# A change to a kernel

A Trainium2 kernel in raw Bass. Each change is traced through the code before it is run; then its result is given, and at the end why.

## The inputs

From the reference program:

~~~python
kernel_name = 'mk_gnn_preln_d4_gnn_r32_fa12d4'
~~~

The reference program's inputs, by name, type and shape:

~~~text
x: float32 [3125, 128]
src: int32 [100000]
dst: int32 [100000]
edge_attr_64: float32 [100000, 64]
edge_type_4: int32 [100000]
edge_weight: float32 [100000]
edge_weight1: float32 [100000, 1]
node_vec1: float32 [3125, 1]
L1_gnn_W: float32 [128, 128]
L1_gnn_att_src: float32 [8, 16]
L1_gnn_att_dst: float32 [8, 16]
L1_gnn_bias: float32 [128]
L2_gnn_W1: float32 [4, 128, 128]
L2_gnn_b1: float32 [128]
L2_gnn_W2: float32 [4, 128, 128]
L2_gnn_b2: float32 [128]
L2_gnn_W3: float32 [4, 128, 128]
L2_gnn_b3: float32 [128]
L3_gnn_Wq: float32 [128, 128]
L3_gnn_bq: float32 [128]
L3_gnn_Wk: float32 [128, 128]
L3_gnn_bk: float32 [128]
L3_gnn_Wv: float32 [128, 128]
L3_gnn_bv: float32 [128]
L3_gnn_We: float32 [64, 8]
L3_gnn_be: float32 [8]
L3_gnn_Wc1: float32 [1, 32]
L3_gnn_bc1: float32 [32]
L3_gnn_Wc2: float32 [32, 8]
L3_gnn_bc2: float32 [8]
L3_gnn_Wd1: float32 [1, 16]
L3_gnn_bd1: float32 [16]
L3_gnn_Wd2: float32 [16, 8]
L3_gnn_bd2: float32 [8]
L3_gnn_Wo: float32 [128, 128]
L3_gnn_bo: float32 [128]
L3_gnn_gamma: float32 [128]
L3_gnn_beta: float32 [128]
~~~

## The kernel

This version passes the check below. Parts that the changes do not touch are left out, as marked.

~~~python
import concourse.bass as bass
from concourse import mybir
from contextlib import ExitStack
F32 = mybir.dt.float32
I32 = mybir.dt.int32
BF16 = mybir.dt.bfloat16
ALU = mybir.AluOpType
ACT = mybir.ActivationFunctionType
AXX = mybir.AxisListType.X
P = 128
N = 3125
D = 128
W = -(-N // P)
NP = W * P
E = 100000
SB = 8
EC = -(-E // (P * 16)) * 16
TE = -(-E // P)
TILE_COLS = -(-TE // P) * P
PAD_DST = 16383
SEND = 7
SENDS = EC // SEND
HEADS = 8
C = D // HEADS
CH = 16
TILES_MIN = -(-E // P) + W
G = 4
R = 4
PSUM_BANK = 512
TG = -(-TILES_MIN // CH)
while (TG * CH) % (R * G) or TG % 3:
    TG += 1
T = TG * CH
SLOTS = T * P
# ... lines 35 to 41 stand in the diff
TT = HT + T
BLOCK = TYPES * P
SHARES = 2 * KD
SPENT = 30
BIG = 1e38
EPS = 1e-5
THETA = (0.5, 0.3, 0.2, 0.1)
class Chain:
    def __init__(self, engine, sem):
        self.engine, self.sem, self.n = engine, sem, 0
    def __call__(self, instruction):
        instruction.then_inc(self.sem, 1)
        self.n += 1
        self.engine.wait_ge(self.sem, self.n)
class Core:
    def __init__(self, nc):
        self.nc, self.held, self.spent = nc, [], []
    def sb(self, ctx, name, shape, dt=F32):
        return ctx.enter_context(self.nc.sbuf_tensor(name, shape, dt))
    def sem(self, name):
        handle = self.nc.alloc_semaphore(name=name)
        self.held[-1].append(handle)
        return handle
    def pool_dma_sems(self, name, places=R):
        return [self.nc.alloc_semaphore(name=f"{name}{h}") for h in range(places)]
def own_semaphores(stage):
    def run(k, *args, **kwargs):
        k.held.append([])
        stage(k, *args, **kwargs)
        k.spent += k.held.pop()
        if len(k.spent) >= SPENT:
            with k.nc.Block() as block:
                @block.gpsimd
                def _(pool):
                    for handle in k.spent:
                        pool.sem_clear(handle)
            for handle in k.spent:
                k.nc.release_semaphore(handle)
            k.spent = []
    return run
def in_one_block(k, *stages):
    with k.nc.Block() as block:
        engines = {"sync": block.sync, "gpsimd": block.gpsimd, "vector": block.vector,
                   "scalar": block.scalar, "tensor": block.tensor}
        for name in engines:
            bodies = [stage[name] for stage in stages if name in stage]
            if bodies:
                @engines[name]
                def _(engine):
                    for body in bodies:
                        body(engine)
def bc(ap, shape):
    return ap.to_broadcast(shape)
def windows_of(packed):
    return [packed // W ** g % W for g in range(G - 1)] + [packed // W ** (G - 1)]
def rows_in(ap):
    return ap.rearrange("(w p) c -> p w c", p=P)
@own_semaphores
def setup(k, io):
    nc = k.nc
    s_load, s_io, s_v = k.sem("x_loaded"), k.sem("iotas_made"), k.sem("setup_steps")
    s_id, s_ones = k.sem("identity_made"), k.sem("ones_made")
    with nc.Block() as block:
        @block.sync
        def _(sp):
            full = N // P
            sp.wait_ge(s_v, 1)
            sp.dma_start(k.x[:, 0:full, :], rows_in(io["x"][0:full * P, :])).then_inc(s_load, 16)
            sp.dma_start(k.x[0:N - full * P, full, :], io["x"][full * P:N, :]).then_inc(s_load, 16)
            sp.wait_ge(s_load, 32)
        @block.gpsimd
        def _(pool):
            pool.iota(k.iota[:, :], [[1, P]], base=0, channel_multiplier=0,
                      allow_small_or_imprecise_dtypes=True).then_inc(s_io, 1)
            pool.iota(k.pid[:, :], [[1, 1]], base=0, channel_multiplier=1,
                      allow_small_or_imprecise_dtypes=True).then_inc(s_io, 1)
        @block.vector
        def _(v):
            v.memset(k.x[:, :, :], 0.0).then_inc(s_v, 1)
            v.memset(k.ones[:, :], 1.0).then_inc(s_ones, 1)
# ... lines 122 to 254 left out
def pair_places(k, ctx, key, node_dst, tmp, heavy, light_key, room, room_free):
# ... lines 256 to 264 left out
    def ranks(v, step, hit, rank, posf):
# ... lines 266 to 297 left out
        levels = [(b + 1, CAPS[b] - (CAPS[b + 1] if b + 1 < KD else 0)) for b in range(KD)]
# ... lines 299 to 650 left out
def sort_and_count(k, io, edges, tiles, unsorted):
# ... lines 652 to 654 left out
    with ExitStack() as ctx:
# ... lines 656 to 674 left out
        first_i = k.sb(ctx, "first_tile", [1, W - KD + 1], I32)
        behind_i = k.sb(ctx, "behind_tile", [1, W - KD], I32)
# ... lines 677 to 709 left out
        def overflow(v, step):
            far, key_near, count = rec[:, :, 3], typ[:, :], pick[:, 0:W]
            step(v.tensor_scalar(key_near, far, KD * P - 0.5, 1000.0, ALU.is_gt, ALU.mult))
# ... lines 713 to 729 left out
        def one_hots(v, n, t, b):
# ... lines 731 to 735 left out
            v.tensor_scalar(hot_dst[:, bass.ds(place, 1), :].rearrange("p a c -> p (a c)"),
                            iota[:, bass.ds(b * P + KD * P, P)], shifted[:, 1, bass.ds(t, 1)], None, ALU.is_equal)\
                .then_inc(s_hot, 1)
        def vector(v):
# ... lines 740 to 764 left out
            step(v.tensor_copy(near_i[:, :], k.first_dst[0:1, KD:KD + 1]))
            step(v.tensor_scalar(first_i[:, :], k.first_dst[0:1, KD:W + 1], k.first_dst[0:1, KD:KD + 1], None,
                                 ALU.subtract))
            step(v.tensor_scalar(behind_i[:, :], first_i[:, 1:W - KD + 1], 1.0, None, ALU.add))
# ... lines 769 to 776 left out
            with v.Fori(0, W - KD) as b:
# ... lines 778 to 787 left out
        def scalar(act):
# ... lines 789 to 794 left out
            with act.Fori(0, W - KD) as b:
# ... lines 796 to 799 left out
                act.copy(k.deg[:, bass.ds(b + KD, 1)], k.ps[B - 1][:, banks[-1][2]:banks[-1][2] + 1]).then_inc(s_row, 1)
# ... lines 801 to 808 left out
        def tensor(pe):
# ... lines 810 to 837 left out
            with pe.Fori(0, W - KD) as b:
# ... lines 839 to 860 left out
        def sync(sp):
            attr["sync"](sp)
            sp.sem_inc(s_out, 16)
            with sp.Fori(0, W - KD) as b:
                sp.wait_ge(s_crow, (b + 2) * B)
                sp.nop(nofuse=True)
                sp.dma_start(k.counts[:, :, bass.ds(b * P + KD * P, P)].rearrange("w p d -> p w d"), crow[:, :, :])\
                    .then_inc(s_out, 16)
            sp.wait_ge(s_out, 16 * (W - KD) + 16)
# ... lines 870 to 1185 left out
                        pe.wait_ge(s_kept, w - K + 1)
                    pe.matmul(k.ps[2 + w % K][:, 0:cols], src_t[:, g % 2, u, :], weights, start=True, stop=True)\
                        .then_inc(s_mm, 1)
        def sync(sp):
            for windows in groups:
                sp.wait_ge(s_kept, windows[-1] + 1)
                to, what = store(windows[0], windows[-1] + 1)
                sp.dma_start(to, what).then_inc(s_out, 16)
            sp.wait_ge(s_out, 16 * len(groups))
        stage = {"scalar": scalar, "vector": vector, "tensor": tensor}
        if store is not None:
            stage["sync"] = sync
        in_one_block(k, stage)
@own_semaphores
def vector_steps(k, tag, steps, loads=(), stores=()):
    nc = k.nc
    s_ld, s_v, s_st = k.sem(f"{tag}_loads"), k.sem(f"{tag}_v"), k.sem(f"{tag}_stores")
    done = {}
    with nc.Block() as block:
        @block.vector
        def _(v):
            step = Chain(v, s_v)
            if loads:
                v.wait_ge(s_ld, 16 * len(loads))
            if steps is not None:
                steps(v, step)
            done["n"] = step.n
        @block.sync
        def _(sp):
            for dst, src in loads:
                sp.dma_start(dst, src).then_inc(s_ld, 16)
            if stores and steps is not None:
                sp.wait_ge(s_v, done["n"])
            for dst, src in stores:
                sp.dma_start(dst, src).then_inc(s_st, 16)
            if stores:
                sp.wait_ge(s_st, 16 * len(stores))
@own_semaphores
def split(k, tag, src, parts):
    with ExitStack() as ctx:
        rest = k.sb(ctx, f"{tag}_rest", [P, W, src.shape[2]])
        def steps(v, step):
            step(v.tensor_copy(parts[:, :, 0, :], src[:, :, :]))
            step(v.tensor_tensor(rest[:, :, :], src[:, :, :], parts[:, :, 0, :], ALU.subtract))
            step(v.tensor_copy(parts[:, :, 1, :], rest[:, :, :]))
            step(v.tensor_tensor(rest[:, :, :], rest[:, :, :], parts[:, :, 1, :], ALU.subtract))
            step(v.tensor_copy(parts[:, :, 2, :], rest[:, :, :]))
        vector_steps(k, f"{tag}_split", steps)
def loc_rows(k, ctx):
    C7 = -(-T // P)
    turned = k.sb(ctx, "loc_turned", [P, C7, P], BF16)
    beyond = k.sb(ctx, "loc_beyond", [R * G, P], BF16)
    s_tr, s_kept, s_set, s_st = (k.sem(f"loc_{name}") for name in ("turned", "kept", "beyond_set", "stored"))
    per = PSUM_BANK // P
    halves = [range(c, min(c + per, C7)) for c in range(0, C7, per)]
    wide = lambda c: min(P, T - c * P)
    def tensor(pe):
        for n, blocks in enumerate(halves):
            if n > 0:
                pe.wait_ge(s_kept, len(halves[n - 1]) * n)
            for c in blocks:
                ins = pe.transpose(k.ps[7][0:wide(c), (c - blocks[0]) * P:(c - blocks[0] + 1) * P],
                                   k.loc[:, c * P:c * P + wide(c)], k.ident[:, :])
            ins.then_inc(s_tr, 1)
    def scalar(act):
        for n, blocks in enumerate(halves):
            act.wait_ge(s_tr, n + 1)
            for c in blocks:
                act.copy(turned[0:wide(c), c, :], k.ps[7][0:wide(c), (c - blocks[0]) * P:(c - blocks[0] + 1) * P])\
                    .then_inc(s_kept, 1)
    def vector(v):
        v.memset(beyond[:, :], -1.0).then_inc(s_set, 1)
    def sync(sp):
        sp.wait_ge(s_kept, C7)
        whole = T // P
        sp.dma_start(k.loc_rows[0:whole * P, :].rearrange("(c q) e -> q c e", q=P), turned[:, 0:whole, :])\
            .then_inc(s_st, 16)
        sp.dma_start(k.loc_rows[whole * P:T, :], turned[0:T - whole * P, whole, :]).then_inc(s_st, 16)
        sp.wait_ge(s_set, 1)
        sp.dma_start(k.loc_rows[T:T + R * G, :], beyond[:, :]).then_inc(s_st, 16)
# ... lines 1266 to 1272 stand in the diff
        self.near = k.sb(ctx, "pair_staged", [P, 2, S, RS])
        self.hot_w = k.sb(ctx, "pair_hot_weight", [P, self.PLACES, BLOCK])
        self.hot_d = k.sb(ctx, "pair_hot_dst", [P, self.PLACES, P])
        self.block_of = k.sb(ctx, "pair_block", [P, 2, KD, BLOCK])
        self.s_near, self.s_hot, self.s_used, self.s_kept = (
            k.sem(f"pair_{name}") for name in ("staged", "hot", "summed", "kept"))
        self.s_st = [k.sem(f"pair_stored{q}") for q in range(2)]
    def part(self, p):
        return range(p * S // self.PARTS, (p + 1) * S // self.PARTS)
    def window(self, j):
        return next(b for b in range(KD) if j < self.first[b + 1])
    def bank(self, b):
        return self.k.ps[2 + b % self.RING][:, 0:BLOCK]
    def one_hots(self, v, a, q, p):
        if p == 0:
            v.wait_ge(self.s_near, a + 1)
        for j in self.part(p):
            place = (q * S + j) % self.PLACES
            v.wait_ge(self.s_used, a * S + (j + 1))
            v.nop(nofuse=True)
            v.tensor_scalar(self.hot_w[:, place, :], self.wide[:, :], self.near[:, q, j, 1:2],
                            self.near[:, q, j, 2:3], ALU.is_equal, ALU.mult).then_inc(self.s_hot, 1)
            v.tensor_scalar(self.hot_d[:, place, :], self.k.iota[:, :], self.near[:, q, j, 3:4], None,
                            ALU.is_equal).then_inc(self.s_hot, 1)
    def sums(self, pe, a, q, p):
        for j in self.part(p):
            b, place = self.window(j), (q * S + j) % self.PLACES
            if j == self.first[b]:
                pe.wait_ge(self.s_kept, a * KD + (b + 1))
            pe.wait_ge(self.s_hot, a * (2 * S) + (2 * j + 2))
            pe.nop(nofuse=True)
            pe.matmul(self.bank(b), self.hot_d[:, place, :], self.hot_w[:, place, :], start=j == self.first[b],
                      stop=j + 1 == self.first[b + 1]).then_inc(self.s_used, 1)
    def stage(self, act, a, q):
        self.near_copy(act, self.edge[:, bass.ds(a * S, S), :], q)
    def near_copy(self, act, what, q):
        act.copy(self.near[:, q, :, :], what).then_inc(self.s_near, 1)
    def keep(self, act, a, q, p, i):
        if p == 0:
            act.wait_ge(self.s_st[q], i * 16 + 16)
        for j in self.part(p):
            b = self.window(j)
            if j + 1 == self.first[b + 1]:
                act.wait_ge(self.s_used, a * S + (self.PLACES + j + 1))
                act.nop(nofuse=True)
                act.copy(self.block_of[:, q, b, :], self.bank(b)).then_inc(self.s_kept, 1)
    def store(self, sp, a, q):
        sp.wait_ge(self.s_kept, a * KD + (self.RING + KD))
        sp.nop(nofuse=True)
        sp.dma_start(self.k.pairs[:, :, bass.ds(a, 1), :].rearrange("b p a c -> p b (a c)"),
                     self.block_of[:, q, :, :]).then_inc(self.s_st[q], 16)
def pair_keys(v, step, k, edge, wide, ctx):
    typ = k.sb(ctx, "pair_type", [P, W * S])
    for t in range(TYPES):
        step(v.tensor_scalar(wide[:, t * P:(t + 1) * P], k.iota[:, :], float(t * P), None, ALU.add))
    step(v.scalar_tensor_tensor(typ[:, :], edge[:, :, 3], -float(TYPES), edge[:, :, 0], ALU.mult, ALU.add))
    step(v.scalar_tensor_tensor(edge[:, :, 1], typ[:, :], float(P), edge[:, :, 1], ALU.mult, ALU.add))
    by_src = edge[:, :, :].rearrange("p (a s) r -> p a s r", s=S)
    step(v.scalar_tensor_tensor(by_src[:, :, :, 1], bc(k.iota[:, 0:W].unsqueeze(2), [P, W, S]), -float(P),
                                by_src[:, :, :, 1], ALU.mult, ALU.add))
    at = 0
    for b in range(KD):
        if b > 0:
            step(v.tensor_scalar(by_src[:, :, at:at + CAPS[b], 3], by_src[:, :, at:at + CAPS[b], 3], -float(b * P),
                                 None, ALU.add))
        at += CAPS[b]
@own_semaphores
def edge_rows(k, tag, table_src, cols_src, by_dst, cols_dst, consume, keep_rows=None, pick=None, beside=None):
    steps = T // (R * G)
    AHEAD = R - 1
    with ExitStack() as ctx:
        a = k.sb(ctx, f"{tag}_by_src", [P, R, G, cols_src])
        st = k.sb(ctx, f"{tag}_st", [P, R, G], I32)
        loc = k.sb(ctx, f"{tag}_loc", [P, R, G * P], BF16)
        hot_t = k.sb(ctx, f"{tag}_hot_t", [P, R, G, P], BF16)
        pairs = beside(ctx) if beside is not None else None
        s_hot, s_mm, s_done = (k.sem(f"{tag}_{name}") for name in ("hot", "by_dst_made", "consumed"))
        s_st, s_loc, s_kept = ([k.sem(f"{tag}_{name}{r}") for r in range(R)] for name in ("staged", "loc_loaded", "kept"))
        s_row = k.pool_dma_sems(f"{tag}_gathered")
        if G * cols_dst <= PSUM_BANK:
# ... lines 1353 to 1355 left out
        def over_groups(engine, body):
# ... lines 1357 to 1361 left out
            per, half = PairBlocks.STEPS, W // 2
# ... lines 1363 to 1368 left out
            for i in range(half * 2 * per, steps):
                for r in range(R):
                    p = (i - half * 2 * per) * R + r
                    body(i * R + r, r, i, (W - 1, 0, p, half, False) if p < PairBlocks.PARTS else None)
# ... lines 1373 to 1424 left out
        def tensor(pe):
            pe.sem_inc(s_mm, 1)
            if pairs is not None:
                pe.sem_inc(pairs.s_used, pairs.PLACES)
                pe.sem_inc(pairs.s_kept, pairs.RING)
# ... lines 1430 to 1444 left out
        def sync(sp):
# ... lines 1446 to 1464 left out
            else:
                for s in pairs.s_st:
                    sp.sem_inc(s, 16)
                per = PairBlocks.STEPS
# ... lines 1469 to 1653 left out
def count_product(k, tag, rows, acc, before=(), after=()):
# ... lines 1655 to 1700 left out
def near_counts(k):
    COLS, OVER = KD * P, 4
    first = [sum(CAPS[:b]) for b in range(KD + 1)]
    window = [b for b in range(KD) for _ in range(CAPS[b])]
    banks = [(c, c * PSUM_BANK, min(PSUM_BANK, COLS - c * PSUM_BANK)) for c in range(-(-COLS // PSUM_BANK))]
    B = len(banks)
    with ExitStack() as ctx:
# ... lines 1708 to 1742 left out
        def vector(v):
# ... lines 1744 to 1752 left out
            for b in range(KD):
# ... lines 1754 to 1778 left out
            v.tensor_copy(k.deg[:, 0:KD], k.ps[6][:, 0:KD]).then_inc(s_deg, 1)
# ... lines 1780 to 1789 left out
        def tensor(pe):
# ... lines 1791 to 1818 left out
            for b in range(KD):
# ... lines 1820 to 1982 left out
def layer_relational(k, io):
# ... lines 1984 to 1987 left out
    RING = 6
    groups = [range(w, min(w + U, W)) for w in range(0, W, U)]
    STEPS = KD * len(groups)
    SUPERS = T // (R * G)
    slots = list(range(len(groups) - 1, STEPS - len(groups)))
    after = [slots[n * len(slots) // SHARES] for n in range(SHARES)]
    table = nc.dram_tensor("l2_table", [NP, TYPES * D], F32).ap()
    with ExitStack() as ctx:
# ... lines 1996 to 2058 left out
        ring = k.sb(ctx, "l2_blocks", [P, RING, U * BLOCK])
# ... lines 2060 to 2067 left out
        s_ld = [k.sem(f"l2_block_loaded{q}") for q in range(RING)]
# ... lines 2069 to 2072 left out
        def sync(sp):
            def load(m):
                b, c = divmod(m % STEPS, len(groups))
                a0, a1 = groups[c][0], groups[c][-1] + 1
                if m >= RING:
                    sp.wait_ge(s_dense, m - RING + 1)
                sp.dma_start(ring[:, m % RING, 0:(a1 - a0) * BLOCK],
                             k.pairs[b, :, a0:a1, :].rearrange("p a c -> p (a c)")).then_inc(s_ld[m % RING], 16)
            for m in range(RING):
                load(m)
            for r in range(ROUNDS):
# ... lines 2084 to 2087 left out
                for m in range(r * STEPS + RING, min((r + 1) * STEPS + RING, ROUNDS * STEPS)):
# ... lines 2089 to 2115 left out
        def vector(v):
            step = Chain(v, s_up)
            for r in range(ROUNDS):
# ... lines 2119 to 2126 left out
                for c, windows in enumerate(groups):
# ... lines 2128 to 2130 left out
                    v.wait_ge(s_dense, (r + 1) * STEPS - len(groups) + c + 1)
# ... lines 2132 to 2142 left out
        def tensor(pe):
# ... lines 2144 to 2146 left out
            for r in range(ROUNDS):
# ... lines 2148 to 2156 left out
                def dense(i):
                    m = r * STEPS + i
                    b, c = divmod(i, len(groups))
                    n = len(groups[c])
                    pe.wait_ge(s_ld[m % RING], 16 * (m // RING + 1))
                    blocks = ring[:, m % RING, :].rearrange("p (a t s) -> p a t s", t=TYPES, s=P)
                    for t in range(TYPES):
                        ins = pe.matmul(k.ps[c][:, 0:n * P].rearrange("p (a s) -> p a s", s=P),
                                        rows[:, b, t * D:(t + 1) * D], blocks[:, 0:n, t, :],
                                        start=b == 0 and t == 0, stop=b == KD - 1 and t == TYPES - 1)
# ... lines 2167 to 2181 left out
                for i in range(STEPS):
# ... lines 2183 to 2315 left out
def program(nc, io, out):
    with ExitStack() as ctx:
        k = Core(nc)
        k.psum = ctx.enter_context(nc.psum_tensor("psum", [P, 8 * PSUM_BANK], F32))
# ... lines 2320 to 2327 left out
        k.before = k.sb(ctx, "before", [P, P])
# ... lines 2329 to 2347 left out
        k.pairs = nc.dram_tensor("pair_blocks", [KD, P, W, BLOCK], F32).ap()
# ... lines 2349 to 2389 left out
~~~

## The check

Each version is built for the chip and then run in the instruction-level simulator with its race detector on. The run must end, and the outputs must be finite and agree with the reference within bounds. A version can fail by a data race, a semaphore race, a deadlock, NaN or inf, wrong values, a read of memory that it has not written, or a refusal by the build. The simulator fills memory that was never written with NaN and refuses most reads of bytes that still belong to an earlier tile.

## Change 1, to the kernel above

~~~diff
--- before.py
+++ after.py
@@ -35,7 +35,7 @@
 L = TG * P
 RS = 4
 TYPES = 4
-CAPS = (7, 3, 2, 2, 2, 2, 1, 1, 1, 1)
+CAPS = (7, 3, 2, 2, 2, 2, 1, 1, 1, 1, 1, 1)
 KD = len(CAPS)
 S = sum(CAPS)
 HT = -(-W * S // CH) * CH
@@ -1266,7 +1266,7 @@
         sp.wait_ge(s_st, 48)
     return {"tensor": tensor, "scalar": scalar, "vector": vector, "sync": sync}
 class PairBlocks:
-    STEPS, PARTS, RING, PLACES = 2, 2 * R, 5, 4
+    STEPS, PARTS, RING, PLACES = 2, 2 * R, KD // 2, 4
     def __init__(self, k, ctx, edge, wide):
         self.k, self.edge, self.wide = k, edge, wide
         self.first = [sum(CAPS[:b]) for b in range(KD + 1)]
~~~

### Trace

1. Hunk one lengthens `CAPS` from 10 to 12 entries. `KD`, `S`, `HT`, `TT`, `SHARES`, the near/far border, `pair_block`, `pair_staged`, `k.pairs`, `STEPS` of the relational layer and the count banks all follow. Hunk two changes `PairBlocks.RING` from 5 to `KD // 2`, which touches the PSUM banks from 2 upward and the credits on `s_kept`.

2. Numbers: KD=12 and S=14+10=24 (was 22). W=25, so W*S=600 and HT=608. TILES_MIN=782+25=807, TG=51, T=816, TT=1424. T does not depend on CAPS, so `steps = T // (R * G)` stays 51.

3. Can `RING` be read in the class body? KD is a module global defined earlier, so its value is 6. `bank(b)` gives `k.ps[2 + b % 6]`, banks 2 to 7, all inside the eight-bank tensor. BLOCK is 512 fp32, exactly one bank.

4. Does the ring stay aligned from one source window to the next? `sums` waits `s_kept >= a*12 + b+1` with 6 credits from `pe.sem_inc(pairs.s_kept, pairs.RING)`. For a=0, b=5 the value is 6, met by credits. For b=6 it is 7, so window 0 has been kept, and both use bank 2. For a=1, b=0 the value is 13, so seven keeps are done, the last being window 6, also bank 2. For a=24, b=11 the value is 300, meaning 294 keeps, the last being a=24, b=5, bank 7. 12 % 6 = 0 keeps this exact; RING 5 would have broken it.

5. One-hot places: `(q * S + j) % 4`. 24 % 4 = 0, so both q start at place 0, and a=1, j=0 waits `s_used >= 25` with 4 credits: product 20 of a=0 is done, which used place 0. At a=0, j=4 the wait is 5, product 0, place 0. This matches.

6. Do parts cover S without a cycle? PARTS=8, so each part has 3 entries. `first` is 0,7,10,12,14,16,18,19,20,21,22,23,24. Part 7 holds j=21,22,23, windows 9,10,11. Starting window 11 needs windows up to 5 kept, and window 5 ends at j=17 in part 5. `keep` waits `a*S + 4 + j+1`, the matmul at that j. `store` waits `a*12 + 18`, that is 12 keeps of that a. No cycle appears in these waits.

7. The last window: half=12, so the main loop covers 48 steps, and steps 48 to 50 give p=0..11, of which 8 are used. Every part runs.

8. near_counts: COLS=1536, giving B=3 banks of 512, where it was 512, 512, 256. B is unchanged, and `k.ps[6][:, 0:KD]` lies above a double set of three. The lines choosing the product banks are left out, but a width of 512 still fits one bank.

9. Far side: `Fori(0, W - KD)` runs 13 trips. The last has b=12, column 24*128=3072 to 3200 of `k.counts`, in range. `deg` column 24 is the last, and the near copy fills 0:12, so no column is left unwritten. SP waits 16*13+16=224, matching 13 stores and one `sem_inc`.

10. Relational layer: seven groups (ps[c], n*P at most one bank) fit if U is 4; U's line is not printed. Then STEPS=84, slots are 6..76 (71 entries), and 24 shares land on distinct slots since 71/24 exceeds 1. `load` waits `m - 5` on `s_dense`, and the tensor wait `16 * (m // 6 + 1)` counts one DMA per ring slot. `k.pairs[b]` reaches b=11, and the DRAM shape follows KD.

11. Levels: differences are nonnegative, the zeros among equal caps existed before, and the last is CAPS[11]-0=1. Edges beyond the caps go to the other list, which now receives no more than before.

12. Space: `pair_block` grows from 40960 to 49152 bytes per partition, `pair_staged` by 64, and edge records of W*S*16 by 800. Totals cannot be formed from the printed lines.

13. Bank 7: does anything beside PairBlocks use it? A printed user is `loc_rows`, a stage dictionary of its own. The lines of `edge_rows` that choose its banks and its consumer are left out, so a conflict there cannot be shown or excluded.

14. Weighing: every printed count follows KD, and RING was moved with it so that KD is a multiple of RING. Riskiest is the new write of bank 7, ordered among pair blocks by `pe.wait_ge(self.s_kept, a * KD + (b + 1))`. Residual risks are an unseen user of bank 7 and SBUF space. The forecast is a pass.

Verdict before the run: it passes the check (chance of passing: 64 in 100).

### Result

The version passed the check.

## Why change 1 passed

A near version failed with a data race:

~~~text
PsumBankConflict: PSUM bank conflict (core 0): PE WRITE(psum) and the earlier Activation READ(psum) both use PSUM bank 2, partitions 0-31, and nothing orders them: the earlier instruction is Activation instruction #449 and engine PE is only synchronized with Activation instructions through #445.
Prior Instruction I-18696 : ACT TensorCopy out=[dt.float32@pair_block_set+5120:[[12288, 128], [1, 512]]] in=[dt.float32@psum_set+1024:[[4096, 128], [1, 512]]]  update:S[pair_kept]++1
[cut]
~~~

From that version to this one:

~~~diff
--- before.py
+++ after.py
@@ -1267,5 +1267,5 @@
     return {"tensor": tensor, "scalar": scalar, "vector": vector, "sync": sync}
 class PairBlocks:
-    STEPS, PARTS, RING, PLACES = 2, 2 * R, 5, 4
+    STEPS, PARTS, RING, PLACES = 2, 2 * R, KD // 2, 4
     def __init__(self, k, ctx, edge, wide):
         self.k, self.edge, self.wide = k, edge, wide
~~~

The place most likely to break is the turn from one source window to the next. `bank(b)` restarts at `b % self.RING`, while the credit `pe.wait_ge(self.s_kept, a * KD + (b + 1))`, after `pe.sem_inc(pairs.s_kept, pairs.RING)`, only proves that the keep RING windows earlier is done. The two agree only if RING divides KD. This rule comes from the code.

With `KD // 2` = 6, a=1, b=0 waits for 13, so seven keeps are done. The last is window 6, and windows 0 and 6 both use bank 2.

In the near version RING is 5 with KD 12. The same matmul waits for 13 with 5 credits, so eight keeps are done, through window 7. Bank 2 was last used by window 10, since 10 % 5 = 0.

The message fits exactly. `pair_block_set+5120` is 10 * 512, window 10 at q=0, and `psum_set+1024` is bank 2. PE is ordered only through Activation #445, while the copy is #449. The PE instruction is cut from the message, so that it is the a=1, b=0 matmul is likely.

The first kernel had KD 10 and RING 5, so divisibility protected it. The skill's PSUM page says a TensorE write beside a ScalarE read of one bank and quadrant raises `PSUM_COLLISION`. This version was not run on a chip.

The trace in hindsight. The forecast was right. Step 4 decided it: it worked the wait of 13 back to seven keeps and window 6, checked 300 against 294 keeps and bank 7, and said "RING 5 would have broken it", which the near run confirms. The recounts of T=816, S=24, 51 steps, 13 far trips, 224, 84 steps with 71 slots, and 49152 bytes agree. Step 8 (the count banks), step 10 (U), step 11 (what the overflow list receives), step 12 (space total) and step 13 (other users of bank 7) rested on left-out lines. The pass settles, for the simulator, that the space suffices and that nothing unordered meets the new use of bank 7.

To carry over. When a change alters the number of windows per round, and the bank index restarts each round while a running semaphore count frees the banks, check that the ring length divides that number, and work the first wait of round two by hand.
